# Start-up of the two-layer graph kernel: PE warm-up matmuls, first input loads on the ACT queue, and the order of ACT's first work

A Trainium2 kernel in raw Bass, reviewed for correctness before it was run.

## The reference

~~~python
import numpy as np
import jax
import jax.numpy as jnp
def _softmax(x, axis=-1):
    return jax.nn.softmax(x, axis=axis)
def _gelu(x):
    return jax.nn.gelu(x, approximate=True)
def _silu(x):
    return jax.nn.silu(x)
def _sigmoid(x):
    return jax.nn.sigmoid(x)
def _layernorm(x, axis=-1, eps=1e-5):
    m = jnp.mean(x, axis=axis, keepdims=True)
    v = jnp.var(x, axis=axis, keepdims=True)
    return (x - m) / jnp.sqrt(v + eps)
def _scatter_add(tgt, idx, src, axis=0):
    return tgt.at[idx].add(src)
def _segment_sum(src, seg, n):
    return jax.ops.segment_sum(src, seg, n)
kernel_name = 'mk_adj_seq_d2_adj_512_8e23d1'
def setup_inputs(seed: int = 0):
    np.random.seed(seed)
    _w = jnp.asarray
    def _rec_inputs():
        import jax
        import jax.numpy as jnp
        _gk = jax.random.key(seed)
        x = -0.0005207 + 1.001 * jax.random.normal(jax.random.fold_in(_gk, 1), (128, 128, 512), jnp.float32)
        _w = (1.0 + jnp.arange(128, dtype=jnp.float32)) ** -0.5
        _w = _w / _w.mean()
        _pij = jnp.clip(0.125 * _w[:, None] * _w[None, :], 0.0, 1.0)
        _a = jax.random.uniform(jax.random.fold_in(_gk, 2), (128, 128, 128)) < _pij
        _a = jnp.logical_or(_a, jnp.swapaxes(_a, -1, -2))
        _a = jnp.logical_or(_a, jnp.eye(128, dtype=bool))
        _af = _a.astype(jnp.float32)
        _af = _af * jax.random.uniform(jax.random.fold_in(_gk, 3), (128, 128, 128), jnp.float32, 0.05, 1)
        adj = _af
        return x, adj
    x, adj = _rec_inputs()
    def _L0_gnn_setup():
        import jax, jax.numpy as jnp
        import numpy as np
        NUM_HEADS = 8
        EPS = 1e-09
        key = jax.random.key(seed)
        ks = jax.random.split(key, 8)
        B, N, D = (2, 2048, 512)
        s = 1.0 / np.sqrt(D)
        x = jax.random.normal(ks[0], (B, N, D), dtype=jnp.float32)
        adjacency = jax.random.uniform(ks[1], (B, N, N), dtype=jnp.float32)
        W_q = jax.random.normal(ks[2], (D, D), dtype=jnp.float32) * s
        W_k = jax.random.normal(ks[3], (D, D), dtype=jnp.float32) * s
        W_v = jax.random.normal(ks[4], (D, D), dtype=jnp.float32) * s
        b_q = jnp.zeros((D,), jnp.float32)
        b_k = jnp.zeros((D,), jnp.float32)
        b_v = jnp.zeros((D,), jnp.float32)
        w_g = jax.random.normal(ks[5], (2 * D,), dtype=jnp.float32) * (1.0 / np.sqrt(2 * D))
        b_g = jnp.zeros((), jnp.float32)
        return {'x': x, 'adjacency': adjacency, 'W_q': W_q, 'b_q': b_q, 'W_k': W_k, 'b_k': b_k, 'W_v': W_v, 'b_v': b_v, 'w_g': w_g, 'b_g': b_g}
    _L0_gnn_all = _L0_gnn_setup()
    _L0_gnn_in = {k: v for k, v in _L0_gnn_all.items() if k in ('W_q', 'b_q', 'W_k', 'b_k', 'W_v', 'b_v', 'w_g', 'b_g', )}
    del _L0_gnn_all
    def _L1_gnn_setup():
        import jax, jax.numpy as jnp
        import numpy as np
        import math
        EMBED = 512
        DFF = 512
        B, N = (8, 2048)
        key = jax.random.key(seed)
        ks = jax.random.split(key, 8)
        node_fts = jax.random.normal(ks[0], (B, N, EMBED), dtype=jnp.float32)
        rel_edges = jax.random.randint(ks[1], (B, N, N), 0, 2).astype(jnp.float32)
        s = 1.0 / math.sqrt(EMBED)
        Wq = jax.random.normal(ks[2], (EMBED, DFF), dtype=jnp.float32) * s
        bq = jnp.zeros((DFF,), dtype=jnp.float32)
        Wk = jax.random.normal(ks[3], (EMBED, DFF), dtype=jnp.float32) * s
        bk = jnp.zeros((DFF,), dtype=jnp.float32)
        Wc = jax.random.normal(ks[4], (EMBED, EMBED), dtype=jnp.float32) * s
        gamma = jnp.ones((EMBED,), dtype=jnp.float32)
        beta = jnp.zeros((EMBED,), dtype=jnp.float32)
        return {'node_fts': node_fts, 'rel_edges': rel_edges, 'Wq': Wq, 'bq': bq, 'Wk': Wk, 'bk': bk, 'Wc': Wc, 'gamma': gamma, 'beta': beta}
    _L1_gnn_all = _L1_gnn_setup()
    _L1_gnn_in = {k: v for k, v in _L1_gnn_all.items() if k in ('Wq', 'bq', 'Wk', 'bk', 'Wc', 'gamma', 'beta', )}
    del _L1_gnn_all
    return {
        "x": x,
        "adj": adj,
        "L0_gnn_W_q": _L0_gnn_in["W_q"],
        "L0_gnn_b_q": _L0_gnn_in["b_q"],
        "L0_gnn_W_k": _L0_gnn_in["W_k"],
        "L0_gnn_b_k": _L0_gnn_in["b_k"],
        "L0_gnn_W_v": _L0_gnn_in["W_v"],
        "L0_gnn_b_v": _L0_gnn_in["b_v"],
        "L0_gnn_w_g": _L0_gnn_in["w_g"],
        "L0_gnn_b_g": _L0_gnn_in["b_g"],
        "L1_gnn_Wq": _L1_gnn_in["Wq"],
        "L1_gnn_bq": _L1_gnn_in["bq"],
        "L1_gnn_Wk": _L1_gnn_in["Wk"],
        "L1_gnn_bk": _L1_gnn_in["bk"],
        "L1_gnn_Wc": _L1_gnn_in["Wc"],
        "L1_gnn_gamma": _L1_gnn_in["gamma"],
        "L1_gnn_beta": _L1_gnn_in["beta"],
    }
def reference(x, adj, L0_gnn_W_q, L0_gnn_b_q, L0_gnn_W_k, L0_gnn_b_k, L0_gnn_W_v, L0_gnn_b_v, L0_gnn_w_g, L0_gnn_b_g, L1_gnn_Wq, L1_gnn_bq, L1_gnn_Wk, L1_gnn_bk, L1_gnn_Wc, L1_gnn_gamma, L1_gnn_beta):
    import jax
    import jax.numpy as jnp
    def _L0_gnn_ref(x, adjacency, W_q, b_q, W_k, b_k, W_v, b_v, w_g, b_g):
        import jax, jax.numpy as jnp
        import numpy as np
        NUM_HEADS = 8
        EPS = 1e-09
        B, N, D = x.shape
        H = NUM_HEADS
        hd = D // H
        Q = (x @ W_q + b_q).reshape(B, N, H, hd)
        K = (x @ W_k + b_k).reshape(B, N, H, hd)
        V = (x @ W_v + b_v).reshape(B, N, H, hd)
        scores = jnp.einsum('bihd,bjhd->bhij', Q, K) / jnp.sqrt(jnp.float32(hd))
        a = x @ w_g[:D]
        c = x @ w_g[D:]
        soul_bias = a[:, :, None] + c[:, None, :] + b_g
        scores = scores + (soul_bias + jnp.log(adjacency + EPS))[:, None, :, :]
        attn = jax.nn.softmax(scores, axis=-1)
        out = jnp.einsum('bhij,bjhd->bihd', attn, V).reshape(B, N, D)
        return out + x
    def _L1_gnn_ref(node_fts, rel_edges, Wq, bq, Wk, bk, Wc, gamma, beta):
        import jax, jax.numpy as jnp
        import numpy as np
        import math
        EMBED = 512
        DFF = 512
        B, N = (8, 2048)
        denom = math.sqrt(DFF)
        q = node_fts @ Wq + bq
        k = node_fts @ Wk + bk
        scores = jnp.einsum('bod,bid->boi', q, k) / denom
        mask = rel_edges == 0
        scores = jnp.where(mask, -1e+18, scores)
        attn = jax.nn.softmax(scores, axis=2)
        attn = jnp.where(mask, 0.0, attn)
        ctx = jnp.einsum('boi,bie->boe', attn, node_fts) @ Wc
        x = node_fts + ctx
        mu = jnp.mean(x, axis=-1, keepdims=True)
        var = jnp.mean(jnp.square(x - mu), axis=-1, keepdims=True)
        out = (x - mu) * jax.lax.rsqrt(var + 1e-05) * gamma + beta
        return out
    x = _L0_gnn_ref(x, adj, L0_gnn_W_q, L0_gnn_b_q, L0_gnn_W_k, L0_gnn_b_k, L0_gnn_W_v, L0_gnn_b_v, L0_gnn_w_g, L0_gnn_b_g)
    x = _L1_gnn_ref(x, adj, L1_gnn_Wq, L1_gnn_bq, L1_gnn_Wk, L1_gnn_bk, L1_gnn_Wc, L1_gnn_gamma, L1_gnn_beta)
    return x
_drawn_inputs = setup_inputs
def setup_inputs(seed=0):
    import zlib
    import numpy as np
    out = dict(_drawn_inputs(seed))
    spreads = {'L0_gnn_b_q': (0.0, 0.274),
     'L0_gnn_b_k': (0.0, 0.8),
     'L0_gnn_b_v': (0.0, 0.1),
     'L1_gnn_bq': (0.0, 0.305),
     'L1_gnn_bk': (0.0, 0.8),
     'L1_gnn_gamma': (1.0, 0.2),
     'L1_gnn_beta': (0.0, 0.1)}
    factors = {}
    for name, (base, spread) in spreads.items():
        noise = np.random.default_rng([zlib.crc32(name.encode()), seed]).standard_normal(out[name].shape)
        drawn = base * np.exp(spread * noise) if base else spread * noise
        out[name] = jnp.asarray(drawn.astype(out[name].dtype))
    for name, factor in factors.items():
        out[name] = (out[name] * factor).astype(out[name].dtype)
    return out
~~~

## The kernel before

This version passed the check below.

Parts that the change does not touch are left out, as marked.

~~~python
from collections import namedtuple
from contextlib import ExitStack
import concourse.bass as bass
from concourse import mybir
P = 128
GRAPHS = 128
D = 512
HEADS = 8
HD = D // HEADS
C = D // P
GG = 4
NG = GRAPHS // GG
COLS = GG * P
PAIR = 2 * GG
BLK = 32
HALF = PAIR // 2
EPS_ADJ = 1e-9
EPS_LN = 1e-5
MASKED = 1e18
SCALE0 = float(HD) ** -0.5
SCALE1 = float(D) ** -0.5
BIG = 3.0e38
Iteration = namedtuple("Iteration", "t u p par l0 l1 second nxt")
def gnn_program(nc, xT, x, adj, wq, wk, wv, wqT1, wkT1, wc, bq0, bk0, bv0, wg, bg, bq1, bk1,
# ... lines 25 to 28 left out
    ALU = mybir.AluOpType
    ACT = mybir.ActivationFunctionType
    AX = mybir.AxisListType
    adj_v = adj.rearrange("g i j -> i g j")
    with ExitStack() as ctx:
        def sb(name, shape, dt=f32):
            return ctx.enter_context(nc.sbuf_tensor(name, shape, dt))
        def sem(name):
            return ctx.enter_context(nc.semaphore(name))
# ... lines 38 to 40 left out
        w_lo = {n: sb(f"w{n}_lo", [P, C, D], f32r) for n in "qkvmc"}
        xT_land = [sb(f"xT_land{i}", [P, C, COLS]) for i in range(2)]
        x_hi = sb("x_hi", [P, C, COLS], f32r)
        x_lo = sb("x_lo", [P, C, COLS], f32r)
        q_sb = [sb(f"q_sb{i}", [P, COLS]) for i in range(2)]
        k_sb = [sb(f"k_sb{i}", [P, COLS]) for i in range(2)]
        v_sb = sb("v_sb", [P, GG, D])
        probs = sb("probs", [P, PAIR, P])
        turned = sb("turned", [P, P // BLK, PAIR, BLK])
        probsT = [sb(f"probsT{i}", [P, P // BLK, PAIR, BLK]) for i in range(2)]
        x1T = sb("x1T", [P, C, COLS])
        x1_hi = sb("x1_hi", [P, C, COLS], f32r)
        x1_lo = sb("x1_lo", [P, C, COLS], f32r)
        g_sb = [sb(f"g_sb{i}", [P, COLS]) for i in range(2)]
        y_hi = [sb(f"y_hi{i}", [P, D], f32r) for i in range(2)]
        y_lo = [sb(f"y_lo{i}", [P, D], f32r) for i in range(2)]
# ... lines 57 to 66 left out
        att1T_lo = sb("att1T_lo", [P, GG, P], f32r)
        scratch = sb("scratch", [P, D])
        gamma_b = sb("gamma_b", [P, D])
        beta_b = sb("beta_b", [P, D])
# ... lines 71 to 92 left out
        bank = [ctx.enter_context(nc.psum_tensor(f"bank{i}", [P, 512], f32)) for i in range(8)]
        PER = dict(pe_q=4, pe_k=4, pe_s=8, pe_v=4, pe_pv=4, pe_g=4, pe_sa=4,
# ... lines 95 to 101 left out
                   pool_gam=4, pool_out=4)
        s = {n: sem(n) for n in PER}
        s_xT = [sem(f"xT_loaded{i}") for i in range(2)]
        s_adj = [sem(f"adj_loaded{i}") for i in range(2)]
        s_xn = [sem(f"xn_loaded{i}") for i in range(2)]
        s_out = [sem(f"out_stored{i}") for i in range(GG)]
        s_pt = [sem(f"probsT_moved{c}") for c in range(C)]
        s_pw = [sem(f"turned_stored{c}") for c in range(C)]
        s_cst0 = sem("c_stored")
        s_crow = sem("c_rows_loaded")
        c_dram = nc.dram_tensor("c_dram", (P, GG), f32, kind="Internal").ap()
        s_as = sem("att_turned_stored")
        s_al = sem("attT_loaded")
        at_dram = nc.dram_tensor("at_dram", (P, GG * P), f32, kind="Internal").ap()
        PT_MOVES = P // BLK
        turn_dram = [nc.dram_tensor(f"turn_dram{c}", (P, PAIR * P), f32, kind="Internal").ap() for c in range(C)]
        s_wld = {n: [sem(f"w{n}_chunk{d}_loaded") for d in range(C)] for n in "qkv"}
        s_x0 = [sem(f"x0_chunk{d}_loaded") for d in range(C)]
        s_wld1 = {n: sem(f"w{n}_loaded") for n in ("q1", "k1", "c")}
        s_cols = sem("cols_loaded")
        s_const = sem("const_loaded")
        s_rows = sem("rows_loaded")
        s_beta = sem("beta_loaded")
        s_hi = {n: sem(f"act_w{n}_hi") for n in "qkvmc"}
        s_lo = {n: sem(f"dve_w{n}_lo") for n in "qkvmc"}
        s_m = sem("pe_m")
        m_banks = (2, 3, 0, 1)
        s_const1 = sem("const1_loaded")
        s_cst = sem("dve_const")
        s_cst1 = sem("dve_const1")
        s_half = sem("dve_half")
        s_last = sem("dve_last_out")
        def nth(name, t, k=0):
            return t * PER[name] + k + 1
        def k_bank(c):
            return bank[(0, 2, 2, 0)[c]]
        def q_bank(c):
            return bank[(1, 3, 3, 1)[c]]
        def s_banks(c):
            return (bank[4], bank[5]) if c % 2 == 0 else (bank[6], bank[7])
        def pv_bank(c, last=False):
            return bank[(4 if last else 2) + c % 2]
        def g_bank(c, last):
            return bank[(0, 1, 2, 3)[c] if last else (2, 3, 0, 1)[c]]
        def sa_bank(last):
            return bank[4]
        def y_bank(g, last):
            return bank[(6, 7, 0, 1)[g] if last else g]
        def y_split(g, last):
            return (x_hi[:, g, :], x_lo[:, g, :]) if last else (y_hi[g % 2][:, :], y_lo[g % 2][:, :])
        def att_land(order):
            return c_rows[:, :].rearrange(f"p (a g s) -> {order}", a=P // BLK, g=GG)
        def ctx_bank(g, last):
            return bank[(5, 3, 6, 7)[g] if last else 4 + g % 2]
        def hi_lo(out_ap, st, mv):
            for i in range(len(st)):
                last = hi_lo_part(out_ap, st[i], mv[i], i == 0, i == len(st) - 1)
            return last
        def hi_lo_part(out_ap, st, mv, start, stop):
            nc.tensor.matmul(out_ap, st[0], mv[0], start=start, stop=False)
            nc.tensor.matmul(out_ap, st[0], mv[1], start=False, stop=False)
            return nc.tensor.matmul(out_ap, st[1], mv[0], start=False, stop=stop)
        def w_cols(n, c):
            return [(w_hi[n][:, d, c * P:(c + 1) * P], w_lo[n][:, d, c * P:(c + 1) * P]) for d in range(C)]
# ... lines 166 to 174 left out
        def iterations(eng, body):
            def step(p, par, **kinds):
                t = 2 * p + par
                body(Iteration(**{**dict(t=t, u=t - 1, p=p, par=par, l0=True, l1=True, second=False,
                                         nxt=True), **kinds}))
            step(0, 0, l1=False)
            step(0, 1, second=True)
            for p in range(1, NG // 2 - 1):
                step(p, 0)
# ... lines 184 to 189 left out
        def _(sp):
            def load_xT(t, par):
                sp.dma_start(flat(xT_land[par]), xT[bass.ds(t * P, P), :]).then_inc(s_xT[par], 16)
            def load_adj(t, par):
                sp.dma_start(adj_sb[par][:, :, :], adj_v[:, bass.ds(t * GG, GG), :]).then_inc(s_adj[par], 16)
            def load_xn(t, g):
                sp.dma_start(xn[g % 2][:, :], x[bass.ds(t * COLS + g * P, P), :]).then_inc(s_xn[g % 2], 16)
            def move_probs(t, c):
                sp.wait_ge(s["dve_t"], nth("dve_t", t, c))
# ... lines 199 to 207 left out
                                 turn_dram[c].rearrange("(a r) (b x) -> b r a x", a=P // BLK, b=P // BLK)[b])\
                        .then_inc(s_pt[c], 16)
            def spread_c(t):
                sp.wait_ge(s["dve_a"], nth("dve_a", t, 3))
                sp.dma_start(c_dram, c_c[:, :]).then_inc(s_cst0, 16)
                sp.wait_ge(s_cst0, 16 * (t + 1))
                if t > 0:
                    sp.wait_ge(s["dve_b"], nth("dve_b", t - 1))
                if t > 1:
                    sp.wait_ge(s["dve_tp"], nth("dve_tp", t - 2))
                sp.dma_start(c_rows[:, :], c_dram.rearrange("(o j) g -> o (j g)", o=1).to_broadcast([P, P * GG]))\
                    .then_inc(s_crow, 16)
            def move_attention(u):
                sp.wait_ge(s["dve_at"], nth("dve_at", u))
                sp.dma_start(at_dram, scratch[:, :]).then_inc(s_as, 16)
                sp.wait_ge(s_as, 16 * (u + 1))
                for b in range(P // BLK):
                    sp.dma_start(c_rows[b * BLK:(b + 1) * BLK, :].rearrange("r (a x) -> r a x", a=P // BLK),
                                 at_dram.rearrange("(a r) (b x) -> b r a x", a=P // BLK, b=P // BLK)[b])\
                        .then_inc(s_al, 16)
            def store(v, g):
                sp.dma_start(out[bass.ds(v * COLS + g * P, P), :], x1n[:, g, :]).then_inc(s_out[g], 16)
            for d in range(C):
                sp.dma_start(v_sb[:, d, :], wk[:, d, :]).then_inc(s_wld["k"][d], 16)
                sp.dma_start(xT_land[0][:, d, :], xT[0:P, d * COLS:(d + 1) * COLS]).then_inc(s_x0[d], 16)
            for d in range(C):
                sp.dma_start(xT_land[1][:, d, :], wq[:, d, :]).then_inc(s_wld["q"][d], 16)
            sp.dma_start(bq0_c, bq0).then_inc(s_cols, 16)
            sp.dma_start(bk0_c, bk0).then_inc(s_cols, 16)
            sp.dma_start(bg_c, bg.to_broadcast([P, 1])).then_inc(s_cols, 16)
            for d in range(C):
                sp.dma_start(wv_land(d), wv[:, d, :]).then_inc(s_wld["v"][d], 16)
            sp.dma_start(wg1_b[:, :], wg[:, 0:D].to_broadcast([P, D])).then_inc(s_const, 16)
            sp.dma_start(wg2_b[:, :], wg[:, D:2 * D].to_broadcast([P, D])).then_inc(s_const, 16)
            for g in range(GG):
                sp.dma_start(xn_first[g], x[g * P:(g + 1) * P, :]).then_inc(s_xn[g % 2], 16)
            sp.dma_start(ident[:, :], ident_in).then_inc(s_const, 16)
            load_adj(0, 0)
            for d in range(C):
                sp.dma_start(wq1_land[d], wqT1[:, d, :]).then_inc(s_wld1["q1"], 16)
            sp.dma_start(x1n[:, :, :], wkT1).then_inc(s_wld1["k1"], 16)
            for c in range(C):
                sp.dma_start(bv0_c[:, c:c + 1], bv0[:, c * P:(c + 1) * P].rearrange("o p -> p o"))\
                    .then_inc(s_rows, 16)
            sp.dma_start(gamma_b[:, :], gamma.to_broadcast([P, D])).then_inc(s_rows, 16)
            sp.dma_start(bq1_c, bq1).then_inc(s_const1, 16)
            sp.dma_start(bk1_c, bk1).then_inc(s_const1, 16)
            sp.dma_start(x1T[:, :, :], wc).then_inc(s_wld1["c"], 16)
            def body(it):
# ... lines 257 to 303 left out
            for g in range(GG):
                sp.wait_ge(s_out[g], 16 * NG)
        @block.tensor
        def _(pe):
            def m_chunk(d):
# ... lines 309 to 313 left out
                for f in range(C):
                    mm = nc.tensor.matmul(bank[m_banks[d]][:, :],
                                          wq1_land[f][:, d * P:(d + 1) * P], x1n[:, f, :],
                                          start=(f == 0), stop=(f == C - 1))
                mm.then_inc(s_m, 1)
            def m_row_term():
                pe.wait_ge(s_const1, 16 * 2)
                pe.wait_ge(s["act_k"], nth("act_k", 0, 3))
                for f in range(C):
                    mm = nc.tensor.matmul(bank[0][:, :], bk1_c[:, f:f + 1].to_broadcast([P, P]),
                                          wq1_land[f], start=(f == 0), stop=(f == C - 1))
                mm.then_inc(s_m, 1)
            def m_columns():
                pe.wait_ge(s["act_q"], nth("act_q", 0, 3))
                for f in range(C):
                    nc.tensor.matmul(bank[1][:, 0:1], bk1_c[:, f:f + 1].to_broadcast([P, P]),
                                     bq1_c[:, f:f + 1], start=(f == 0), stop=(f == C - 1))
                for d in range(C):
                    for f in range(C):
                        mm = nc.tensor.matmul(bank[1][:, 1 + d:2 + d], x1n[:, f, d * P:(d + 1) * P],
                                              bq1_c[:, f:f + 1], start=(f == 0), stop=(f == C - 1))
                mm.then_inc(s_m, 1)
# ... lines 336 to 349 left out
            def project_v(t, g):
                if g >= 2:
                    pe.wait_ge(s["act_v"], nth("act_v", t, g - 2))
                hi_lo(bank[g % 2][:, :], act_rows(x_hi, x_lo, g), w_rows("v")).then_inc(s["pe_v"], 1)
            def scores(t, c):
                pe.wait_ge(s["act_q"], nth("act_q", t, c))
# ... lines 356 to 360 left out
                for g in range(GG):
                    cols_g = slice(g * P, (g + 1) * P)
                    for e in range(2):
                        rows_e = slice(e * HD, (e + 1) * HD)
                        mm = nc.tensor.matmul(s_banks(c)[e][:, cols_g], q_sb[c % 2][rows_e, cols_g],
                                              k_sb[c % 2][rows_e, cols_g], start=True, stop=True)
                        if g == GG - 1:
                            mm.then_inc(s["pe_s"], 1)
            def pv(t, c, last=False):
# ... lines 370 to 373 left out
                for g in range(GG):
                    for e in range(2):
                        mm = nc.tensor.matmul(b[e * HD:(e + 1) * HD, g * P:(g + 1) * P],
                                              v_sb[:, g, c * P + e * HD:c * P + (e + 1) * HD],
                                              probsT[c % 2][:, :, e * GG + g, :], start=True, stop=True)
                mm.then_inc(s["pe_pv"], 1)
            def context(v, g, last=False):
# ... lines 381 to 388 left out
            def pair_scores(u, c, last):
                pe.wait_ge(s["act_g"], nth("act_g", u, c))
                for g in range(GG):
                    cols_g = slice(g * P, (g + 1) * P)
                    mm = nc.tensor.matmul(sa_bank(last)[:, cols_g], g_sb[c % 2][:, cols_g],
                                          x1T[:, c, cols_g], start=(c == 0 and g == 0),
                                          stop=(c == C - 1), skip_group_check=True)
                mm.then_inc(s["pe_sa"], 1)
            def turn_attention(u):
                pe.wait_ge(s["dve_att1"], nth("dve_att1", u))
                for g in range(GG):
                    mm = nc.tensor.transpose(bank[2][:, g * P:(g + 1) * P], att1[:, g, :], ident[:, :])
                mm.then_inc(s["pe_tp"], 1)
            def layer1_alone(u):
# ... lines 403 to 405 left out
                def g_part(c, d):
                    return part(g_bank(c, True), w_cols("m", c), act_cols(x1_hi, x1_lo), d)
                def y_part(g, d):
                    return part(y_bank(g, True), act_rows(x1_hi, x1_lo, g), w_rows("c"), d)
                context_rest(w)
                pe.wait_ge(s["dve_x1"], nth("dve_x1", u, 1))
# ... lines 412 to 418 left out
                pe.wait_ge(s["dve_res"], nth("dve_res", w, 2))
                pv(u, 2, True)
                pe.wait_ge(s["dve_res"], nth("dve_res", w, 3))
                pv(u, 3, True)
                pe.wait_ge(s["dve_x1"], nth("dve_x1", u, 2))
                for c in range(C):
                    g_part(c, 2)
                pe.wait_ge(s["dve_x1"], nth("dve_x1", u, 3))
                for c in range(C):
                    g_part(c, 3).then_inc(s["pe_g"], 1)
                for c in range(C):
                    pair_scores(u, c, True)
                for y in range(2):
                    y_part(y, 2)
                    y_part(y, 3).then_inc(s["pe_y"], 1)
                for y in range(2, GG):
                    pe.wait_ge(s["act_g"], nth("act_g", u, y - 2))
                    if y == GG - 1:
                        pe.wait_ge(s["act_g"], nth("act_g", u, 3))
                        turn_attention(u)
                    for d in range(C):
                        mm = y_part(y, d)
                    mm.then_inc(s["pe_y"], 1)
                pe.wait_ge(s["dve_tp"], nth("dve_tp", u))
                for g in range(GG):
                    context(u, g, True)
            def first_step():
                project_k(0, 0)
                project_q(0, 0)
                project_k(0, 1)
                project_q(0, 1)
                pe.wait_ge(s_lo["v"], C)
                pe.wait_ge(s["act_k"], nth("act_k", 0, 0))
                project_v(0, 0)
                pe.wait_ge(s["act_q"], nth("act_q", 0, 0))
                project_v(0, 1)
                scores(0, 0)
                scores(0, 1)
                project_v(0, 2)
                project_v(0, 3)
                for d in range(C):
                    m_chunk(d)
                for c in range(2, 4):
                    pe.wait_ge(s_lo["m"], 2 * c - 3)
                    project_k(0, c)
                    pe.wait_ge(s_lo["m"], 2 * c - 2)
                    project_q(0, c)
                pe.wait_ge(s["act_k"], nth("act_k", 0, 2))
                pv(0, 0)
                pe.wait_ge(s["act_q"], nth("act_q", 0, 2))
                pv(0, 1)
                scores(0, 2)
# ... lines 471 to 543 left out
                pv(t, 0)
                pe.wait_ge(s["act_q"], nth("act_q", t, 2))
                pv(t, 1)
                pe.wait_ge(s["dve_sa"], nth("dve_sa", u))
                scores(t, 2)
                scores(t, 3)
                yw(0)
                yw(1)
                yw(2)
                pe.wait_ge(s["dve_tp"], nth("dve_tp", u))
                pe.wait_ge(s["dve_max"], nth("dve_max", t, 5))
                context(u, 0)
                context(u, 1)
                yw(3)
            iterations(pe, body)
        @block.scalar
        def _(act):
            def x_hi_chunk(par, c):
                nc.scalar.activation(x_hi[:, c, :], xT_land[par][:, c, :], ACT.Copy).then_inc(s["act_x"], 1)
            def m_high(d):
                act.wait_ge(s_m, d + 1)
                nc.scalar.activation(w_hi["m"][:, d, :], bank[m_banks[d]][:, :], ACT.Copy, scale=-SCALE1)\
                  .then_inc(s_hi["m"], 1)
            for d in range(C):
                act.wait_ge(s_wld["k"][d], 16)
                nc.scalar.activation(w_hi["k"][:, d, :], v_sb[:, d, :], ACT.Copy).then_inc(s_hi["k"], 1)
                act.wait_ge(s_x0[d], 16)
                x_hi_chunk(0, d)
            for d in range(C):
                act.wait_ge(s_wld["q"][d], 16)
                nc.scalar.activation(w_hi["q"][:, d, :], xT_land[1][:, d, :], ACT.Copy, scale=-SCALE0)\
                  .then_inc(s_hi["q"], 1)
            for d in range(C):
                act.wait_ge(s_wld["v"][d], 16)
                nc.scalar.activation(w_hi["v"][:, d, :], wv_land(d), ACT.Copy).then_inc(s_hi["v"], 1)
            act.wait_ge(s_cst, 1)
            def log_adj(t, loads, par):
                act.wait_ge(s_adj[par], 16 * loads)
                nc.scalar.activation(ln_adj[:, :, :], adj_sb[par][:, :, :], ACT.Ln,
                                     bias=eps_c).then_inc(s["act_ln"], 1)
            log_adj(0, 1, 0)
            def k_out(t, c):
                act.wait_ge(s["pe_k"], nth("pe_k", t, c))
                nc.scalar.activation(k_sb[c % 2][:, :], k_bank(c)[:, :], ACT.Identity,
                                     bias=bk0_c[:, c:c + 1]).then_inc(s["act_k"], 1)
            def q_out(t, c):
                act.wait_ge(s["pe_q"], nth("pe_q", t, c))
                nc.scalar.activation(q_sb[c % 2][:, :], q_bank(c)[:, :], ACT.Identity,
                                     bias=nbq0_c[:, c:c + 1]).then_inc(s["act_q"], 1)
            def v_out(t, g):
                act.wait_ge(s["pe_v"], nth("pe_v", t, g))
                nc.scalar.activation(v_sb[:, g, :], bank[g % 2][:, :], ACT.Copy).then_inc(s["act_v"], 1)
            def exps(t, c, h):
                act.wait_ge(s["dve_max"], nth("dve_max", t, 2 * c + h))
                for k in range(h * HALF, (h + 1) * HALF):
                    op = nc.scalar.activation(probs[:, k, :], probs[:, k, :], ACT.Exp,
                                              bias=nmax[:, k:k + 1], scale=-1.0,
                                              accum_out=sums[:, k:k + 1])
                op.then_inc(s["act_exp"], 1)
            def x1hi(t, c):
                act.wait_ge(s["dve_pv"], nth("dve_pv", t, c))
                nc.scalar.activation(x1_hi[:, c, :], x1T[:, c, :], ACT.Copy).then_inc(s["act_x1"], 1)
            def norm(v, g):
                act.wait_ge(s["pool_nmr"], nth("pool_nmr", v, g))
                nc.scalar.activation(x1n[:, g, :], x1n[:, g, :], ACT.Identity,
                                     bias=lnst[:, g, 3:4], scale=lnst[:, g, 2:3]).then_inc(s["act_nrm"], 1)
            def g_out(u, c, last):
                if u == 0 and c == 0:
                    act.wait_ge(s_cst1, 2)
                act.wait_ge(s["pe_g"], nth("pe_g", u, c))
                if last and c >= 2:
                    act.wait_ge(s["pe_sa"], nth("pe_sa", u, c - 2))
                nc.scalar.activation(g_sb[c % 2][:, :], g_bank(c, last)[:, :], ACT.Identity,
                                     bias=u1_c[:, c:c + 1]).then_inc(s["act_g"], 1)
            def exp1(u):
                act.wait_ge(s["dve_max1"], nth("dve_max1", u))
                for g in range(GG):
                    op = nc.scalar.activation(att1[:, g, :], att1[:, g, :], ACT.Exp,
# ... lines 622 to 624 left out
            def y_out(u, g, last):
                act.wait_ge(s["pe_y"], nth("pe_y", u, g))
                if g >= 2 and not last:
                    act.wait_ge(s["pe_ctx"], nth("pe_ctx", u, g - 2))
                nc.scalar.activation(y_split(g, last)[0], y_bank(g, last)[:, :], ACT.Copy)\
                  .then_inc(s["act_y"], 1)
            def att1T_high(u, last):
                if last:
                    act.wait_ge(s["pe_tp"], 1)
                    nc.scalar.activation(flat(att1T_hi), bank[2][:, :], ACT.Copy).then_inc(s["act_tp"], 1)
                    return
                act.wait_ge(s_al, 16 * PT_MOVES * (u + 1))
                nc.scalar.activation(att1T_hi[:, :, :].rearrange("p g (a s) -> p g a s", a=P // BLK),
                                     att_land("p g a s"), ACT.Copy).then_inc(s["act_tp"], 1)
            def next_x_high(it):
                act.wait_ge(s["pe_q"], nth("pe_q", it.t, C - 1))
                act.wait_ge(s_xT[1 - it.par], 16 * (it.p + 1))
                for c in range(C):
                    x_hi_chunk(1 - it.par, c)
            def this_log_adj(it):
                act.wait_ge(s["dve_b"], nth("dve_b", it.t - 1))
                log_adj(it.t, it.p + 1, it.par)
            def layer1_alone(u):
                w = u - 1
                x1hi(u, 0)
                x1hi(u, 1)
                for g in range(GG):
                    norm(w, g)
                x1hi(u, 2)
                x1hi(u, 3)
                for c in range(C):
                    g_out(u, c, True)
                y_out(u, 0, True)
                y_out(u, 1, True)
                exp1(u)
                y_out(u, 2, True)
                att1T_high(u, True)
                y_out(u, 3, True)
                for g in range(GG):
                    norm(u, g)
            def first_step(it):
                k_out(0, 0)
                q_out(0, 0)
                k_out(0, 1)
                q_out(0, 1)
                v_out(0, 0)
                v_out(0, 1)
                exps(0, 0, 0)
                v_out(0, 2)
                exps(0, 0, 1)
                v_out(0, 3)
                m_high(0)
                exps(0, 1, 0)
                m_high(1)
                exps(0, 1, 1)
                m_high(2)
                act.wait_ge(s_wld1["c"], 16)
                nc.scalar.activation(w_hi["c"][:, :, :], x1T[:, :, :], ACT.Copy).then_inc(s_hi["c"], 1)
                m_high(3)
                k_out(0, 2)
                q_out(0, 2)
                k_out(0, 3)
                q_out(0, 3)
                next_x_high(it)
                for c in range(2, 4):
                    exps(0, c, 0)
                    exps(0, c, 1)
            def body(it):
                t, u, w = it.t, it.u, it.t - 2
                if not it.l1:
# ... lines 695 to 709 left out
                this_log_adj(it)
                act.wait_ge(s["pe_pv"], nth("pe_pv", u, C - 1))
                v_out(t, 0)
                v_out(t, 1)
# ... lines 714 to 720 left out
                g_out(u, 1, False)
                exps(t, 1, 0)
                exps(t, 1, 1)
                g_out(u, 2, False)
                g_out(u, 3, False)
                exp1(u)
                k_out(t, 2)
                q_out(t, 2)
                k_out(t, 3)
                q_out(t, 3)
                if it.nxt:
                    next_x_high(it)
                exps(t, 2, 0)
                att1T_high(u, False)
                exps(t, 2, 1)
                y_out(u, 0, False)
                y_out(u, 1, False)
                exps(t, 3, 0)
                y_out(u, 2, False)
                y_out(u, 3, False)
                exps(t, 3, 1)
            iterations(act, body)
        @block.vector
        def _(dve):
            nc.vector.memset(eps_c, EPS_ADJ)
            nc.vector.memset(eps1_c, EPS_LN)
            nc.vector.memset(minus_c, -1.0)
            nc.vector.memset(half_c, -0.5).then_inc(s_half, 1)
            def x_low_chunk(d):
                dve.wait_ge(s["act_x"], d + 1)
                nc.vector.tensor_tensor(x_lo[:, d, :], xT_land[0][:, d, :], x_hi[:, d, :].bitcast(f32),
                                        ALU.subtract).then_inc(s["dve_x"], 1)
            def m_low(d):
                dve.wait_ge(s_hi["m"], d + 1)
                nc.vector.scalar_tensor_tensor(out=w_lo["m"][:, d, :], in0=bank[m_banks[d]][:, :],
                                               scalar=-SCALE1,
                                               in1=w_hi["m"][:, d, :].bitcast(f32), op0=ALU.mult,
                                               op1=ALU.subtract).then_inc(s_lo["m"], 1)
            for d in range(C):
                dve.wait_ge(s_hi["k"], d + 1)
                nc.vector.tensor_tensor(w_lo["k"][:, d, :], v_sb[:, d, :], w_hi["k"][:, d, :].bitcast(f32),
                                        ALU.subtract).then_inc(s_lo["k"], 1)
                x_low_chunk(d)
            for d in range(C):
                dve.wait_ge(s_hi["q"], d + 1)
                nc.vector.scalar_tensor_tensor(out=w_lo["q"][:, d, :], in0=xT_land[1][:, d, :],
                                               scalar=-SCALE0, in1=w_hi["q"][:, d, :].bitcast(f32),
                                               op0=ALU.mult, op1=ALU.subtract).then_inc(s_lo["q"], 1)
            dve.wait_ge(s_cols, 16 * 3)
            nc.vector.tensor_scalar(nbq0_c, bq0_c, -SCALE0, None, ALU.mult)
            nc.vector.tensor_scalar(nbg_c, bg_c, -1.0, None, ALU.mult).then_inc(s_cst, 1)
            for d in range(C):
                dve.wait_ge(s_hi["v"], d + 1)
                nc.vector.tensor_tensor(w_lo["v"][:, d, :], wv_land(d), w_hi["v"][:, d, :].bitcast(f32),
                                        ALU.subtract).then_inc(s_lo["v"], 1)
            dve.wait_ge(s_cst, 1)
            def carry_wait(semaphore, value, word):
                dve.wait_ge(semaphore, value)
# ... lines 779 to 817 left out
            def residual0(t, c, last=False):
                dve.wait_ge(s["pe_pv"], nth("pe_pv", t, c))
                nc.vector.scalar_tensor_tensor(out=x1T[:, c, :], in0=pv_bank(c, last)[:, :],
                                               scalar=bv0_c[:, c:c + 1], in1=xT_land[t % 2][:, c, :],
                                               op0=ALU.add, op1=ALU.add).then_inc(s["dve_pv"], 1)
            def x1lo(t, c):
# ... lines 824 to 826 left out
            def gate(rows, t, g):
# ... lines 828 to 831 left out
                elif t > 0:
                    dve.wait_ge(s["dve_a"], nth("dve_a", t - 1, GG - 1))
                    dve.wait_ge(s_cst0, 16 * t)
                nc.vector.tensor_tensor_reduce(out=scratch[:, :], in0=rows, in1=wg1_b[:, :],
                                               scale=-1.0, scalar=nbg_c, op0=ALU.mult, op1=ALU.add,
                                               accum_out=a_c[:, GG * (t % 2) + g:GG * (t % 2) + g + 1])
# ... lines 838 to 863 left out
            def row_term(u, g):
# ... lines 865 to 869 left out
                else:
                    dve.wait_ge(s["dve_a"], nth("dve_a", NG - 1, 3))
                nc.vector.tensor_tensor_reduce(out=scratch[:, :], in0=x1n[:, g, :], in1=v1_b[:, :],
                                               scale=1.0, scalar=r0_c, op0=ALU.mult, op1=ALU.add,
                                               accum_out=r_c[:, g:g + 1]).then_inc(s["dve_r"], 1)
            def masked_scores(u, last):
                adj_u = adj_sb[u % 2]
                dve.wait_ge(s["dve_r"], nth("dve_r", u, 3))
                nc.vector.tensor_scalar(flat(mask), flat(adj_u), 0.0, None, ALU.not_equal)
                nc.vector.tensor_scalar(scratch[:, :], flat(adj_u), 0.0, MASKED, ALU.is_equal,
                                        ALU.mult).then_inc(s["dve_mask"], 1)
                dve.wait_ge(s["dve_mask"], nth("dve_mask", u))
# ... lines 882 to 888 left out
                dve.wait_ge(s["dve_sa"], nth("dve_sa", u))
                nc.vector.tensor_tensor(flat(att1), flat(att1), scratch[:, :], ALU.add)\
                  .then_inc(s["dve_sub"], 1)
                dve.wait_ge(s["dve_sub"], nth("dve_sub", u))
# ... lines 893 to 902 left out
            def att1T_low(u, last):
                dve.wait_ge(s["act_tp"], nth("act_tp", u))
                if last:
                    nc.vector.tensor_tensor(flat(att1T_lo), bank[2][:, :], flat(att1T_hi).bitcast(f32),
                                            ALU.subtract).then_inc(s["dve_tp"], 1)
                    return
# ... lines 909 to 913 left out
            def turn_attention(u):
                dve.wait_ge(s["dve_att1"], nth("dve_att1", u))
                if u + 2 < NG:
                    dve.wait_ge(s["dve_a"], nth("dve_a", u + 2, 2))
                nc.vector.transpose(scratch[:, :].rearrange("p (b g s) -> p b g s", b=P // BLK, g=GG),
                                    att1[:, :, :].rearrange("p g (b r) -> p b g r", b=P // BLK))\
                  .then_inc(s["dve_at"], 1)
# ... lines 921 to 933 left out
            def first_step():
# ... lines 935 to 959 left out
                dve.wait_ge(s_m, C + 1)
                nc.vector.tensor_scalar(v1_b[:, :], bank[0][:, :], -SCALE1, None, ALU.mult)\
                  .then_inc(s_cst1, 1)
                dve.wait_ge(s_m, C + 2)
                nc.vector.tensor_scalar(r0_c, bank[1][:, 0:1], -SCALE1, None, ALU.mult)
                nc.vector.tensor_scalar(u1_c, bank[1][:, 1:1 + C], -SCALE1, None, ALU.mult)\
                  .then_inc(s_cst1, 1)
                dve.wait_ge(s_cst1, 2)
                recips(0, 3)
            def layer1_alone(u):
# ... lines 970 to 974 left out
                x1lo(u, 1)
                residual0(u, 2, True)
                residual0(u, 3, True)
                x1lo(u, 2)
                x1lo(u, 3)
                for a in range(P // BLK):
                    x1_rows(u, a)
                for g in range(GG):
                    row_term(u, g)
                masked_scores(u, True)
                y_low(u, 0, True)
                y_low(u, 1, True)
                attention1(u)
                y_low(u, 2, True)
                att1T_low(u, True)
                y_low(u, 3, True)
                for g in range(GG):
                    residual1(u, g, True)
                for g in range(1, GG):
                    dve.wait_ge(s["act_nrm"], nth("act_nrm", u, g))
# ... lines 995 to 1057 left out
        def _(pool):
# ... lines 1059 to 1067 left out
            def next_x_low(t):
                for c in range(C):
                    pool.wait_ge(s["act_x"], nth("act_x", t + 1, c))
                    nc.gpsimd.tensor_tensor(x_lo[:, c, :], xT_land[(t + 1) % 2][:, c, :],
                                            x_hi[:, c, :].bitcast(f32), ALU.subtract).then_inc(s["pool_x"], 1)
            def sigma(v, g):
# ... lines 1074 to 1116 left out
def kernel(x, adj, L0_gnn_W_q, L0_gnn_b_q, L0_gnn_W_k, L0_gnn_b_k, L0_gnn_W_v, L0_gnn_b_v, L0_gnn_w_g,
# ... lines 1118 to 1143 left out
    ins = {n: nc.dram_tensor(f"in_{n}", a.shape, mb.dt.from_np(a.dtype), kind="ExternalInput").ap()
           for n, a in arrays.items()}
    out = nc.dram_tensor("out", (GRAPHS * P, D), mb.dt.float32, kind="ExternalOutput").ap()
# ... lines 1147 to 1150 left out
~~~

## The change

The change shortens the time before the first projections run at full rate. PE runs eight throwaway matmuls on a zeroed piece of `scratch` while the weights are still loading, so its clock gate opens early. The first four chunks of `xT` are issued from the ACT queue, so that SP's sequencer no longer has to issue them between the `wk` loads. ACT also evacuates the first K and Q projections before it takes the log of the first adjacency block, so those banks drain sooner.

~~~diff
--- before.py
+++ after.py
@@ -129,8 +129,9 @@
         s_const1 = sem("const1_loaded")
         s_cst = sem("dve_const")
         s_cst1 = sem("dve_const1")
         s_half = sem("dve_half")
+        s_zero = sem("dve_zeroed")
         s_last = sem("dve_last_out")
         def nth(name, t, k=0):
             return t * PER[name] + k + 1
         def k_bank(c):
@@ -228,9 +229,8 @@
             def store(v, g):
                 sp.dma_start(out[bass.ds(v * COLS + g * P, P), :], x1n[:, g, :]).then_inc(s_out[g], 16)
             for d in range(C):
                 sp.dma_start(v_sb[:, d, :], wk[:, d, :]).then_inc(s_wld["k"][d], 16)
-                sp.dma_start(xT_land[0][:, d, :], xT[0:P, d * COLS:(d + 1) * COLS]).then_inc(s_x0[d], 16)
             for d in range(C):
                 sp.dma_start(xT_land[1][:, d, :], wq[:, d, :]).then_inc(s_wld["q"][d], 16)
             sp.dma_start(bq0_c, bq0).then_inc(s_cols, 16)
             sp.dma_start(bk0_c, bk0).then_inc(s_cols, 16)
@@ -441,9 +441,14 @@
                     mm.then_inc(s["pe_y"], 1)
                 pe.wait_ge(s["dve_tp"], nth("dve_tp", u))
                 for g in range(GG):
                     context(u, g, True)
+            def wake():
+                pe.wait_ge(s_zero, 1)
+                for i in range(8):
+                    nc.tensor.matmul(bank[7][:, 0:P], scratch[:, 0:P], scratch[:, 0:P], start=True, stop=True)
             def first_step():
+                wake()
                 project_k(0, 0)
                 project_q(0, 0)
                 project_k(0, 1)
                 project_q(0, 1)
@@ -564,8 +569,10 @@
                 act.wait_ge(s_m, d + 1)
                 nc.scalar.activation(w_hi["m"][:, d, :], bank[m_banks[d]][:, :], ACT.Copy, scale=-SCALE1)\
                   .then_inc(s_hi["m"], 1)
             for d in range(C):
+                act.dma_start(xT_land[0][:, d, :], xT[0:P, d * COLS:(d + 1) * COLS]).then_inc(s_x0[d], 16)
+            for d in range(C):
                 act.wait_ge(s_wld["k"][d], 16)
                 nc.scalar.activation(w_hi["k"][:, d, :], v_sb[:, d, :], ACT.Copy).then_inc(s_hi["k"], 1)
                 act.wait_ge(s_x0[d], 16)
                 x_hi_chunk(0, d)
@@ -575,14 +582,12 @@
                   .then_inc(s_hi["q"], 1)
             for d in range(C):
                 act.wait_ge(s_wld["v"][d], 16)
                 nc.scalar.activation(w_hi["v"][:, d, :], wv_land(d), ACT.Copy).then_inc(s_hi["v"], 1)
-            act.wait_ge(s_cst, 1)
             def log_adj(t, loads, par):
                 act.wait_ge(s_adj[par], 16 * loads)
                 nc.scalar.activation(ln_adj[:, :, :], adj_sb[par][:, :, :], ACT.Ln,
                                      bias=eps_c).then_inc(s["act_ln"], 1)
-            log_adj(0, 1, 0)
             def k_out(t, c):
                 act.wait_ge(s["pe_k"], nth("pe_k", t, c))
                 nc.scalar.activation(k_sb[c % 2][:, :], k_bank(c)[:, :], ACT.Identity,
                                      bias=bk0_c[:, c:c + 1]).then_inc(s["act_k"], 1)
@@ -662,12 +667,14 @@
                 y_out(u, 3, True)
                 for g in range(GG):
                     norm(u, g)
             def first_step(it):
+                act.wait_ge(s_cst, 1)
                 k_out(0, 0)
                 q_out(0, 0)
                 k_out(0, 1)
                 q_out(0, 1)
+                log_adj(0, 1, 0)
                 v_out(0, 0)
                 v_out(0, 1)
                 exps(0, 0, 0)
                 v_out(0, 2)
@@ -741,8 +748,9 @@
                 exps(t, 3, 1)
             iterations(act, body)
         @block.vector
         def _(dve):
+            nc.vector.memset(scratch[:, 0:P], 0.0).then_inc(s_zero, 1)
             nc.vector.memset(eps_c, EPS_ADJ)
             nc.vector.memset(eps1_c, EPS_LN)
             nc.vector.memset(minus_c, -1.0)
             nc.vector.memset(half_c, -0.5).then_inc(s_half, 1)
~~~

## The check

The check is the build for the chip, then a run in the instruction-level simulator with its race detector on. The run must end, and the outputs must be finite and agree with the reference within bounds. The ways it can end:

A. it passes
B. a data race: two accesses to the same memory (SBUF, PSUM or DRAM) that nothing orders, a PSUM bank conflict among them
C. a semaphore race: a wait that different increments can meet, or an increment or clear that is not ordered with a wait and can change what the wait sees
D. deadlock or hang: instructions wait on each other for ever, whether the build finds the cycle, the simulator stops, or the run times out
E. NaN or inf turns up in an output or on the way
F. wrong values: finite, but they differ from the reference by more than the check allows
G. a read of memory that was never written or still holds another tile's data, or an access out of bounds
H. the build refuses the kernel: no space, an operand or instruction that the hardware rules do not allow, or a check of the builder such as low-precision accumulation
I. the chip stops the program with an error

## The review, before the run

**x0 loads moved to ACT.** `act.dma_start(xT_land[0][:, d, :], ...)` still increments `s_x0[d]` by 16, with one semaphore per chunk. ACT waits `s_x0[d]` at 16 before `x_hi_chunk`. DVE reads the same chunk in `x_low_chunk` after `act_x`, so it is ordered transitively. Later users of `xT_land[0]` follow those readers. Safe.

**ACT reorder.** `act.wait_ge(s_cst, 1)` now opens `first_step`, ahead of the first users of `bk0_c`, `nbq0_c` and `eps_c`. DVE increments `s_cst` after `wait_ge(s_cols, 16 * 3)` and after the memsets, so all three are ready. `log_adj(0, 1, 0)` still increments `act_ln` once.

**Deadlock.** The first four projections use banks 0, 1, 2 and 3, so PE needs no evacuation between them. They depend on the weight and x splits from the preambles. ACT's `k_out` and `q_out` therefore finish, and `log_adj` then waits only for an SP load that has no wait in front of it. `project_v(0, 0)` needs `s_lo["v"]` and `act_k`, and both come. No cycle found.

**Wake operands.** `scratch[:, 0:P]` is written by the memset and guarded by `pe.wait_ge(s_zero, 1)`. Exactly those columns are read. Operands and bank are fp32, the output is 128 columns, and `s_zero` has one increment and one wait. No unwritten bytes and no NaN.

**Bank 7.** The next writer in the visible code is `scores(0, 1)`, which is also on PE and later in program order. Per the Trainium skill's TensorE page, matmuls start and end in program order. ACT and DVE do not touch the bank before a score semaphore. `start=True` on the scores overwrites the zeros.

**scratch after the wake.** This place deserves the least trust. The eight matmuls read `scratch[:, 0:P]` and carry no `then_inc`, so they signal nothing when they finish. The next writer of `scratch` is `gate` for t = 0 on DVE: `tensor_tensor_reduce(out=scratch[:, :], ...)`. Its visible guard, `elif t > 0`, does not apply to the first step, and the diff adds no wait there.

Could DVE already be ordered after PE by another path?
- DVE's visible preamble waits are `s_hi["k"]`, `act_x`, `s_hi["q"]`, `s_cols`, `s_hi["v"]` and `s_cst`. These trace back to loads, ACT splits and DVE itself. ACT's preamble waits on no PE result.
- The gates must precede the first softmax. They feed `c_c`, `spread_c`, `c_rows` and the bias. `exps(0, 0, 0)` waits on `dve_max`, which needs that bias.
- `m_high(0)` follows `exps(0, 0, 1)` on ACT, so `m_low` cannot precede the gates either. The residual needs `pv`, which needs the probabilities.

Every visible DVE wait that rests on PE work thus comes after the t = 0 gates. Only a PE wait in the omitted lines could order the two, and none was needed before this change.

In real time the wake should finish long before the gate's inputs have landed. That is a margin of timing, with no semaphore edge behind it. It leaves a write-after-read on `scratch` between PE and DVE.

The memset followed by the gate is a write after a write on DVE alone. It is covered by `dve.wait_ge(s_cst, 1)`, since a later DVE instruction raises `s_cst`.

**Numerics.** No arithmetic of the result changes. If the race were not reported, the values should match.

A repair would put a `then_inc` on the last wake matmul and a DVE wait on it before the first gate. A tile that nothing else writes would also do.

Chances: A 17, B 75, C 1, D 2, E 1, F 1, G 1, H 2, I 0.

Forecast: B

## The result

The version failed with a data race.

~~~text
RaceCondition: Single-core race (core 0)
WRITE(scratch) without proper synchronization with prior op READ(scratch) which is PE instruction #8, but this WRITE is only synchronized with PE instructions through #0.
Prior Instruction I-2159 :  PE Matmult out=[dt.float32@bank7_set:[[512, 128], [1, 128]]] in=[dt.float32@scratch_set:[[512, 128], [1, 128]], dt.float32@scratch_set:[[512, 128], [1, 128]]] start_tensor_calc=True stop_tensor_calc=True tile_size=(128, 128) tile_position=(0, 0) 
Current Instruction I-18392 : DVE TENSOR_TENSOR_REDUCE wait:S[xn_loaded1]>=32 out=[dt.float32@scratch_set:[[512, 128], [1, 512]], dt.float32@a_c_set:[[8, 128], [1, 1]]] in=[dt.float32@xn0_set:[[512, 128], [1, 512]], dt.float32@wg1_b_set:[[512, 128], [1, 512]], dt.float32@consts_set+1:[[16, 128], [1, 1]], -1] isa_opcode=174 verify=True op_name=TENSOR_TENSOR_REDUCE rd1_en=True subdim=0 shape=CustomDveShape.TTSS imm2=0.0 row=1 perf_max=0 stateful=False 
~~~

## The repair

A later version passed the same check. Against the failing version:

~~~diff
--- before.py
+++ after.py
@@ -439,19 +439,19 @@
                     for d in range(C):
                         mm = y_part(y, d)
                     mm.then_inc(s["pe_y"], 1)
                 pe.wait_ge(s["dve_tp"], nth("dve_tp", u))
                 for g in range(GG):
                     context(u, g, True)
             def wake():
                 pe.wait_ge(s_zero, 1)
                 for i in range(8):
-                    nc.tensor.matmul(bank[7][:, 0:P], scratch[:, 0:P], scratch[:, 0:P], start=True, stop=True)
+                    nc.tensor.matmul(bank[7][:, 0:P], ln_adj[:, 0, :], ln_adj[:, 0, :], start=True, stop=True)
             def first_step():
                 wake()
                 project_k(0, 0)
                 project_q(0, 0)
                 project_k(0, 1)
                 project_q(0, 1)
                 pe.wait_ge(s_lo["v"], C)
                 pe.wait_ge(s["act_k"], nth("act_k", 0, 0))
                 project_v(0, 0)
@@ -743,19 +743,19 @@
                 y_out(u, 0, False)
                 y_out(u, 1, False)
                 exps(t, 3, 0)
                 y_out(u, 2, False)
                 y_out(u, 3, False)
                 exps(t, 3, 1)
             iterations(act, body)
         @block.vector
         def _(dve):
-            nc.vector.memset(scratch[:, 0:P], 0.0).then_inc(s_zero, 1)
+            nc.vector.memset(ln_adj[:, 0, :], 0.0).then_inc(s_zero, 1)
             nc.vector.memset(eps_c, EPS_ADJ)
             nc.vector.memset(eps1_c, EPS_LN)
             nc.vector.memset(minus_c, -1.0)
             nc.vector.memset(half_c, -0.5).then_inc(s_half, 1)
             def x_low_chunk(d):
                 dve.wait_ge(s["act_x"], d + 1)
                 nc.vector.tensor_tensor(x_lo[:, d, :], xT_land[0][:, d, :], x_hi[:, d, :].bitcast(f32),
                                         ALU.subtract).then_inc(s["dve_x"], 1)
             def m_low(d):
~~~

## Which parts matter

Each of these was run through the same check:

- only the part of the repair at lines 448 to 448 (from `nc.tensor.matmul(bank[7][:, 0:P], scratch[:, 0:P], scratch[:, 0:P], st`) of the failing version: read memory that it had not written, or went out of bounds ("RuntimeError: Attempt to read data for sbuf tensor ln_adj (id: 43) accessed memory that's uninitialized")
- only the part of the repair at lines 752 to 752 (from `nc.vector.memset(scratch[:, 0:P], 0.0).then_inc(s_zero, 1)`) of the failing version: read memory that it had not written, or went out of bounds ("RuntimeError: Attempt to read data for sbuf tensor scratch (id: 50) accessed memory that's uninitialized")

## Why

The fault is in the new `wake()` and in the buffer it reads. PE issues eight times `nc.tensor.matmul(bank[7][:, 0:P], scratch[:, 0:P], scratch[:, 0:P], start=True, stop=True)`. The front edge is guarded: DVE's memset raises `s_zero`, and PE waits `s_zero` at 1. The back edge is not. The matmuls carry no `then_inc`, and no later DVE wait before the next write of `scratch` rests on PE.

That next write is in `gate`: `nc.vector.tensor_tensor_reduce(out=scratch[:, :], in0=rows, ...)`. The tool's current instruction is this one: a DVE TENSOR_TENSOR_REDUCE that writes all 512 columns of `scratch` and one column of `a_c`. The `a_c` operand is printed without an offset, so `GG * (t % 2) + g` is 0, which means g = 0 and an even t.

Its wait is `S[xn_loaded1]>=32`. The start-up loop over `xn_first` sends g = 1 and g = 3 to `s_xn[1]`, and 2 × 16 = 32. This fits t = 0, where the branch `elif t > 0` adds nothing. The wait concerns a DMA, not PE.

The prior instruction is a PE matmul into 128 columns of `bank7`, with both inputs from `scratch`. In the printed code only `wake()` has that form. The tool says the write is synchronised with PE only "through #0", while the read is PE instruction #8. The eight matmuls fit that number, though the message does not define its numbering. So a write follows a read on another engine, and no semaphore joins the two.

The repair moves the warm-up to `ln_adj[:, 0, :]`, in the matmul operands and in the memset. The next write of that tile is ACT's `log_adj(0, 1, 0)`, which in `first_step` stands after `k_out` and `q_out` for c = 0 and 1. `k_out` begins with `act.wait_ge(s["pe_k"], nth("pe_k", t, c))`, and PE reaches `project_k(0, 0)` only after `wake()`. The Trainium skill's page on TensorE states that matmuls start and complete in program order, so that projection's completion implies the warm-up reads are done.

The memset is ordered before the log by the same chain: `s_zero`, the wake, `pe_k`, then ACT. This is a real ordering, so the repair cures the race and does not merely silence the check.

The two one-line runs show that the lines belong together. With only line 448 changed, PE reads `ln_adj` before anything wrote it. With only line 752 changed, PE reads `scratch` unwritten. Each run stops on the uninitialised read, so neither says anything separately about the race.

The repair leans on a part of the original change: `log_adj(0, 1, 0)` had been moved behind the first evacuations. In the earlier order it stood in ACT's preamble, with no PE wait in front of it, so `ln_adj` would have had the same missing edge there (not run).

The ACT-issued `xT` loads, the moved `s_cst` wait and the use of bank 7 are unchanged in the passing version, so they are not at fault.

The evidence does not show whether a `then_inc` on the last wake matmul, with a DVE wait before the first gate, would also pass (not run). It also does not show how close in time the two accesses came.

## On a chip

Wrong output looks unlikely from the printed code: the warm-up products are thrown away, and `scores(0, 1)` later overwrites those columns of bank 7 with `start=True`, so a spoiled read of `scratch` would not reach a result. The Trainium skill's page on SBUF gives PE its own read ports, so no engine conflict is stated either. This rests on the code and that page; no run on a chip is shown.

## The review in hindsight

The forecast was right, and the tool named the same pair: the wake matmuls' read of `scratch` and the gate's write on DVE. The deciding step was to look at the back edge of the new read. The review noted that the matmuls "carry no `then_inc`, so they signal nothing when they finish". It then went through DVE's visible waits for one that rests on PE work before the t = 0 gates, and found none.

Part of that was inference, because lines of `gate` and of DVE's `first_step` are left out. The message "only synchronized with PE instructions through #0" settles it.

The remark on bank 7 held, since the passing version keeps that bank.

There is one gap in the suggested repairs. The review offered a semaphore or "a tile that nothing else writes". It did not notice that a tile which is rewritten later can serve as well when its next writer already waits on PE work that comes after the warm-up. With `log_adj(0, 1, 0)` moved behind `k_out` and `q_out`, `ln_adj` was such a tile. The review did say that the values should match if the race were not reported. It did not spell out the reason, that any spoiled data would be discarded; this bears on harm on a chip but not on the check.

## What to carry to other kernels

When a change adds a throwaway read of a borrowed buffer, check both edges: what orders the fill before the read, and what orders the read before the buffer's next writer on any engine. A discarded result does not excuse the read from the race check. Look for a buffer whose next writer already waits on the completion of a later compute instruction of the reading engine, and check that this completion implies that the read is done (a `nop` or a DMA issued from that engine's queue gives no such assurance, unless a wait of that engine on the read's completion or a drain stands before it). Change the fill and the read together, since here each alone left an uninitialised read.
